# A change to a kernel

A Trainium2 kernel in raw Bass. Each change is traced through the code before it is run; then its result is given, and at the end why.

## The inputs

From the reference program:

~~~python
kernel_name = 'mk_xattn_ffn_d2_seqx_r8_4cc5ed'
~~~

The reference program's inputs, by name, type and shape:

~~~text
x: float32 [32, 128, 128]
ctx_1024: float32 [32, 128, 128]
mask_BxSxS2_ik1: int32 [32, 128, 128]
L0_xattn_Wq: float32 [128, 128]
L0_xattn_Wk: float32 [128, 128]
L0_xattn_Wv: float32 [128, 128]
L0_xattn_Wo: float32 [128, 128]
L0_ffn_W1: float32 [512, 128]
L0_ffn_b1: float32 [512]
L0_ffn_W2: float32 [128, 512]
L0_ffn_b2: float32 [128]
L1_xattn_Wq: float32 [128, 128]
L1_xattn_bq: float32 [128]
L1_xattn_Wk: float32 [32, 128]
L1_xattn_bk: float32 [32]
L1_xattn_Wv: float32 [32, 128]
L1_xattn_bv: float32 [32]
L1_xattn_Wo: float32 [128, 128]
L1_xattn_bo: float32 [128]
L1_xattn_ln_g: float32 [128]
L1_xattn_ln_b: float32 [128]
L1_ffn_wg_red: float32 [16, 128]
L1_ffn_wg: float32 [8, 16]
L1_ffn_w1: float32 [8, 128, 512]
L1_ffn_b1: float32 [8, 512]
L1_ffn_w2: float32 [8, 512, 128]
L1_ffn_b2: float32 [8, 128]
~~~

## The kernel

This version passes the check below. Parts that the changes do not touch are left out, as marked.

~~~python
from contextlib import ExitStack
import numpy as np
import concourse.bass as bass
from concourse import mybir
ALU = mybir.AluOpType
ACT = mybir.ActivationFunctionType
AX = mybir.AxisListType
F32 = mybir.dt.float32
BF16 = mybir.dt.bfloat16
F16 = mybir.dt.float16
I32 = mybir.dt.int32
B, S, D = 32, 128, 128
HEADS, DK = 16, 8
KV1 = 4
FF = 512
FC = FF // 128
EXPERTS, GATE = 8, 16
# ... lines 18 to 20 left out
PAIRS = B // 2
BODY = 6
AHEAD = 8
START = -4
EARLY = 6
NB = (B - AHEAD) // BODY
# ... lines 27 to 29 left out
STRIDE = 8
MAXROW = SLOTS
TILE = 64
# ... lines 33 to 38 stand in the diff
RW = 2 * D + 4
SCORE_AT, TOKEN_AT = 2 * D, 2 * D + 1
TOKENS = B * S
# ... lines 42 to 45 left out
BIG_ROUND = 12582912.0
def build(nc, a, out):
    ctx = ExitStack()
    with ctx:
        def sb(name, shape, dt=F32):
            return ctx.enter_context(nc.sbuf_tensor(name, shape, dt))
        sems = {}
        def sem(name):
            if name not in sems:
                sems[name] = ctx.enter_context(nc.semaphore(name))
            return sems[name]
        def count(value):
            return max(value, 0) if isinstance(value, int) else value
        SCORE = ctx.enter_context(nc.psum_tensor("score", [128, 2, 512], F32))
        SCORET = ctx.enter_context(nc.psum_tensor("scoreT", [128, 2, 512], F32))
        bank = [SCORE[:, 0, :], SCORE[:, 1, :], SCORET[:, 0, :], SCORET[:, 1, :]]
        bank += [ctx.enter_context(nc.psum_tensor(f"bank{i}", [128, 512], F32)) for i in range(4, 8)]
# ... lines 63 to 68 left out
        XR = sb("XR", [128, B, RW])
        X = XR[:, :, D:2 * D]
        eye = sb("eye", [128, 128])
# ... lines 72 to 89 left out
        WG = sb("WG", [128, GATE])
        wgr = sb("wgr", [EXPERTS, GATE])
        M1 = sb("M1", [128, EXPERTS, FF])
        M2 = sb("M2", [128, EXPERTS, FC, 128])
        M2b = sb("M2b", [96, EXPERTS, 128])
        rank = sb("rank", [128, EXPERTS])
# ... lines 96 to 108 stand in the diff
        rest = [sb(f"rest{i}", [128, PAIR]) for i in range(2)]
        piece = [sb(f"piece{i}", [128, 3, PAIR], BF16) for i in range(2)]
        Qs = [sb(f"Qs{i}", [128, HEADS // 2, PAIR], BF16) for i in range(3)]
# ... lines 112 to 132 left out
        qred = sb("qred", [128, 2])
        qgam = sb("qgam", [128, 2])
# ... lines 135 to 155 left out
        wgs = sb("wgs", [EXPERTS, 2, GATE])
# ... lines 157 to 169 left out
        first = sb("first", [128, 3, EXPERTS + 1])
        blank = sb("blank", [128, EXPERTS, RW])
        zero = blank[:, 0, 0:2 * D]
# ... lines 173 to 179 left out
        before = sb("before", [128, 128], BF16)
# ... lines 181 to 205 left out
        X_CHUNKS = 4
        FIRST_LOADED, LOADED, EXPERTS_LOADED = 16 * len(first_loads), 16 * len(other_loads), 16 * len(expert_loads)
# ... lines 208 to 210 left out
        def run(step, t):
            body["i"] = t // BODY
            step(t, t % BODY)
# ... lines 214 to 220 stand in the diff
                body["i"] = i
# ... lines 222 to 228 stand in the diff
            with eng.Fori(1, (PAIRS - EARLY) // 2) as i:
                for b in range(2):
                    step(i * 2 + b, b)
            for p in range(PAIRS - EARLY, PAIRS):
                step(p, p % 2)
        def is_batch(t):
            return not isinstance(t, int) or 0 <= t < B
        def is_pair(p):
            return not isinstance(p, int) or 0 <= p < PAIRS
        def pair(k):
            return body["i"] * (BODY // 2) + k // 2
# ... lines 240 to 256 left out
        def _(sp):
            def load_x_chunk(c):
                w = B // X_CHUNKS
                sp.dma_start(X[:, c * w:(c + 1) * w, :], xd[:, c * w:(c + 1) * w, :]).then_inc(sem(f"x_loaded{c}"), 16)
# ... lines 261 to 263 left out
            def attention(L):
# ... lines 265 to 303 left out
                def step(t, j):
                    if j % 2 == 0:
                        stack_q(j + 4)
                    else:
                        stack_k(j + 3)
                        load_ctx(j + 7)
                        if L:
                            load_adj(j + 5)
                    max_rows(t + 1, j + 1)
# ... lines 313 to 318 left out
                        sp.dma_start(dst, src).then_inc(sem("weights_loaded"), 16)
# ... lines 320 to 327 left out
            sp.dma_start(rows_d[0:DUMMIES * 128, 0:2 * D].rearrange("(n p) w -> p n w", p=128),
                         zero.unsqueeze(1).broadcast_to([128, DUMMIES, 2 * D])).then_inc(sem("rows_blank"), 16)
            sp.dma_start(rows_d[0:DUMMIES * 128, 2 * D:RW], a["tails"][0:DUMMIES * 128]).then_inc(sem("rows_blank"), 16)
# ... lines 331 to 335 left out
            for e in range(EXPERTS):
                row = sp.value_load(ends[0:1, e:e + 1], min_val=0, max_val=(EXPERTS + 1) * REGION - 128)
                sp.dma_start(rows_d[bass.ds(row, 128), :], blank[:, e, :]).then_inc(sem("rows_blank"), 16)
            def first_row(j):
                return sp.value_load(base[0:1, bass.ds(j, 1)], min_val=0, max_val=(EXPERTS + 1) * REGION - 128)
            def load_xn(j, r, row):
                sp.wait_ge(sem("b_transposed"), count(j - TURNS + 1))
                sp.dma_start(XA[r], rows_d[bass.ds(row, 128), 0:D]).then_inc(sem(f"xa_loaded{r}"), 16)
            def load_x(j, r, row):
                sp.wait_ge(sem("b_y_ready"), count(j - TURNS + 1))
                sp.wait_ge(sem("b_numbered"), count(j - TURNS + 1))
                sp.dma_start(XB[r], rows_d[bass.ds(row, 128), D:RW]).then_inc(sem(f"xb_loaded{r}"), 16)
# ... lines 348 to 352 left out
            def step(j, r, turn):
                if body["entered"]:
                    rows[(r + 1) % TURNS], rows[(r + 2) % TURNS] = first_row(j + 1), first_row(j + 2)
                    body["entered"] = False
                if not isinstance(j, int) or j + TURNS < BLOCKS:
                    rows[r] = first_row(j + TURNS)
                    load_xn(j + TURNS, r, rows[r])
                if not isinstance(j, int) or 0 <= j + 1 < BLOCKS:
                    load_x(j + 1, (r + 1) % TURNS, rows[(r + 1) % TURNS])
            block_loop(sp, step, -TURNS, BLOCKS)
        @block.tensor
# ... lines 364 to 376 stand in the diff
                m = n_kv * DK
                NORM = (2, 4)[L]
                WQ, WK, WV, WO = ((W0[:, 0, :], W0[:, 2, :], W0[:, 4, :], W0[:, 5, :]) if L == 0 else
                                  (W1Q[:], W1K[:], W1V[:], W1O[:]))
                def xn_transposes(k, t):
                    p = pair(k)
                    if is_pair(p):
                        pe.wait_ge(sem("xn_ready"), 2 * (p + P0) + 2)
# ... lines 385 to 440 left out
                    pe.wait_ge(sem("maxima"), count(2 * (t + T0) + half))
# ... lines 442 to 480 left out
                def pv(t, half, k):
# ... lines 482 to 487 left out
                    for r in range(2):
                        c = half * 2 + r
                        for i in range(HQ):
                            at = (packed_head(c, i) if L == 0 else c) * VCOL - r * HALF
# ... lines 492 to 533 left out
                def step(t, j):
                    scores(t + 2, 0, j + 2)
                    pv(t - 1, 1, j - 1)
                    scoresT(t, 0, j)
                    max_transpose(t + 1)
                    out_transpose(t - 2)
                    project(j, 0)
                    regroup(t - 1, j - 1)
                    project(j, 1)
                    scoresT(t, 1, j)
                    scores(t + 2, 1, j + 2)
                    pv(t, 0, j)
                    out_project(t - 2)
                    if j % 2 == 0:
                        project_v(j + 4, t)
                    else:
                        xn_transposes(j + 7, t)
                return step
            def ffn(early):
# ... lines 553 to 569 left out
                def down(p, b):
                    pe.wait_ge(sem("f_relu"), FC * (p + 1))
                    for h in range(2):
                        pe.wait_ge(sem("f_added"), count(2 * p + h - 1))
                        for c in range(FC):
                            mm = nc.tensor.matmul(bank[(4, 7)[h]][:, 0:128], hT[:, b, c, h * S:(h + 1) * S], F2[:, c, :],
                                                  start=(c == 0), stop=(c == FC - 1))
                        mm.then_inc(sem("f_down"), 1)
                def step(p, b):
                    transposes(p + 2, b)
                    up(p + 1, 1 - b)
                    down(p, b)
                    run_early(early, p)
# ... lines 583 to 588 stand in the diff
            def gate():
                G = B // 4
                def transposes(g):
# ... lines 592 to 594 left out
                    for h in range(4):
                        mm = nc.tensor.transpose(bank[g % 2][:, h * S:(h + 1) * S], XR[:, 4 * g + h, 0:D], eye[:])
# ... lines 597 to 636 left out
                nc.tensor.matmul(bank[6][:, 0:EXPERTS], onesb[:], sums[:, G - 1, :], start=True, stop=True).then_inc(sem("counted"), 1)
            def experts():
                def step(j, r, turn):
                    n1, n2 = (r + 1) % TURNS, (r + 2) % TURNS
                    if not isinstance(j, int) or j + 2 < BLOCKS:
                        pe.wait_ge(sem(f"xa_loaded{n2}"), 16 * (turn + (r + 2) // TURNS))
                        pe.wait_ge(sem("b_xT_ready"), count(j + 2))
                        nc.tensor.transpose(bank[0][:, 0:128], XA[n2], eye[:]).then_inc(sem("b_transposed"), 1)
# ... lines 645 to 652 left out
                    if not isinstance(j, int) or 0 <= j < BLOCKS:
# ... lines 654 to 658 left out
                        for c in range(FC):
                            mm = nc.tensor.matmul(bank[4 + r][:, 0:D], bhT[r][:, c * 128:(c + 1) * 128],
                                                  M2[:, bass.ds(e, 1), c:c + 1, :].rearrange("p o c n -> p (o c n)"),
                                                  start=False, stop=(c == FC - 1))
                        mm.then_inc(sem("b_down"), 1)
                pe.wait_ge(sem("biases_cut"), 1)
                block_loop(pe, step, -2, BLOCKS)
            step = attention(0)
# ... lines 667 to 676 stand in the diff
        @block.scalar
        def _(act):
            act.wait_ge(sem("ones_set"), 1)
            nc.scalar.activation(warm[:], ones[:, 0:1], ACT.Exp).then_inc(sem("warm"), 1)
            def attention(L):
                T0, P0 = L * B, L * PAIRS
                def evac_xnT(k):
                    p = pair(k)
                    if is_pair(p):
# ... lines 686 to 715 left out
                def exps(t, half):
                    if is_batch(t):
                        act.wait_ge(sem("scoresT_ready"), 2 * (t + T0) + half + 1)
                        act.wait_ge(sem("pv_done"), count(2 * (t + T0) + half - 1))
                        nc.scalar.activation(P32[:, half * 2:half * 2 + 2, :], SCORET[:], ACT.Exp, scale=SCALE).then_inc(sem("exp_done"), 1)
# ... lines 721 to 725 left out
                def evac_max(t, k):
                    if is_batch(t):
# ... lines 728 to 730 left out
                        act.wait_ge(sem(f"max_rows{L}{k % 2}"), count(16 * pair(k)))
                        nc.scalar.copy(negpT[k % 2][:], MAXT).then_inc(sem("negmaxT_ready"), 1)
                def evac_out(t):
                    if is_batch(t):
# ... lines 735 to 738 left out
                        else:
                            nc.scalar.activation(oT[:], OUTT, ACT.Identity, bias=cols[:, 3:4], scale=cols[:, 2:3]
                                                 ).then_inc(sem("outT_ready"), 1)
# ... lines 742 to 752 stand in the diff
                    exps(t, 0)
                    evac_max(t + 1, j + 1)
                    evac_out(t - 2)
                    if j % 2 == 0:
                        high(j + 4, 1)
                    else:
                        high(j + 5, 0)
                    exps(t, 1)
                    if L:
                        if j % 2 == 0:
                            whole(j + 6, 0)
                        else:
                            whole(j + 5, 1)
                    if L == 0 and j % 2 == 0:
                        values(j + 4)
                    if j % 2 == 0:
                        normalise(j + 8)
                    else:
                        evac_xnT(j + 7)
                return step
            def ffn(early):
                def evac_xnT(p, b):
                    if is_pair(p):
                        act.wait_ge(sem("f_transposed"), p + 1)
                        act.wait_ge(sem("f_up"), count(2 * (p - 1)))
                        nc.scalar.copy(fxnT[:, b, :], bank[b][:, 0:PAIR]).then_inc(sem("f_xnT_ready"), 1)
                def relus(p, b):
                    if is_pair(p):
                        for c in range(FC):
                            act.wait_ge(sem("f_up"), 2 * p + c // 2 + 1)
                            act.wait_ge(sem("f_down"), count(2 * (p - 1)))
                            nc.scalar.activation(hT[:, b, c, :], bank[2 + c // 2][:, c % 2 * PAIR:(c % 2 + 1) * PAIR], ACT.Relu,
                                                 bias=F1b[:, c:c + 1]).then_inc(sem("f_relu"), 1)
                def step(p, b):
                    evac_xnT(p + 2, b)
                    relus(p + 1, 1 - b)
                    run_early(early, p)
                evac_xnT(0, 0)
                evac_xnT(1, 1)
                relus(0, 0)
                pair_loop(act, step)
            def gate():
# ... lines 795 to 801 left out
                for g in range(G + 4):
# ... lines 803 to 812 left out
                    if 1 <= g <= G:
                        act.wait_ge(sem("m_reduced"), g)
                        act.wait_ge(sem("m_logits"), count(g - 2))
                        nc.scalar.copy(xrT[(g - 1) % 2][:], bank[2 + (g - 1) % 2][0:GATE, :]).then_inc(sem("m_reduced_read"), 1)
            def experts():
                def step(j, r, turn):
                    n1, n2 = (r + 1) % TURNS, (r + 2) % TURNS
                    if not isinstance(j, int) or j + 2 < BLOCKS:
                        act.wait_ge(sem("b_transposed"), count(j + 3))
                        nc.scalar.copy(bxT[n2], bank[0][:, 0:128]).then_inc(sem("b_xT_ready"), 1)
                    if not isinstance(j, int) or 0 <= j + 1 < BLOCKS:
                        act.wait_ge(sem("b_up"), count(j + 2))
                        for c in range(FC):
                            ins = nc.scalar.activation(bhT[n1][:, c * 128:(c + 1) * 128], bank[1 + n1][:, c * 128:(c + 1) * 128],
                                                       ACT.Gelu, bias=b1e[n1][:, c:c + 1])
                        ins.then_inc(sem("b_gelu"), 1)
# ... lines 829 to 833 left out
            act.wait_ge(sem("weights_loaded"), LOADED)
            body_loop(act, step, START)
            early = attention(1)
# ... lines 837 to 841 left out
        def _(pool):
            nc.gpsimd.memset(powers[:, 0:4], -0.5).then_inc(sem("powers_set"), 1)
            nc.gpsimd.memset(powers[:, 4:5], 0.5).then_inc(sem("powers_set"), 1)
            nc.gpsimd.memset(powers[:, 5:9], LN_EPS).then_inc(sem("powers_set"), 1)
# ... lines 846 to 851 left out
            def rstd_of(name, index, n, mv_, rs_, depth=1):
                pool.wait_ge(sem(name + "_stats"), count(2 * n * (index + 1)))
                pool.wait_ge(sem(name), count(n * (index + 1 - depth)))
# ... lines 855 to 860 stand in the diff
                    p = pair(k)
                    if is_pair(p):
                        nm = "qk"[which]
                        pool.wait_ge(sem(f"{nm}_rotated"), 2 * p + 2)
                        pool.wait_ge(sem(f"{nm}_pieces"), count(3 * (p + P0)))
                        nc.gpsimd.tensor_tensor(full[which][:], rotA[which][:], rotB[which][:], ALU.add).then_inc(sem(f"{nm}_full"), 1)
                def cut(k, which):
                    p = pair(k)
                    if is_pair(p):
# ... lines 870 to 873 left out
                        nc.gpsimd.tensor_tensor(pc[0:m, 1, :], f, h, ALU.subtract).then_inc(sem(f"{nm}_pieces"), 1)
                        nc.gpsimd.tensor_tensor(r, f, h, ALU.subtract).then_inc(sem(f"{nm}_pieces"), 1)
                        pool.wait_ge(sem(f"{nm}_pieces"), 3 * (p + P0) + 2)
                        nc.gpsimd.tensor_tensor(pc[0:m, 2, :], r, pc[0:m, 1, :], ALU.subtract).then_inc(sem(f"{nm}_pieces"), 1)
                def split_max(t, k):
                    if is_batch(t):
                        nm = negmax[:, k % 2]
                        pool.wait_ge(sem("maxima"), 2 * (t + T0) + 2)
                        pool.wait_ge(sem("negmax_transposed"), count(t + T0))
                        nc.gpsimd.tensor_tensor(negp[:, :, 0, :], nm, zero[:, 0:HEADS].rearrange("p (r h) -> p r h", r=2), ALU.add).then_inc(sem("negmax_split"), 1)
                        pool.wait_ge(sem("negmax_split"), 4 * (t + T0) + 1)
                        nc.gpsimd.tensor_tensor(negrest[:], nm, negp[:, :, 0, :], ALU.subtract).then_inc(sem("negmax_split"), 1)
                        nc.gpsimd.tensor_tensor(negp[:, :, 1, :], nm, negp[:, :, 0, :], ALU.subtract).then_inc(sem("negmax_split"), 1)
                        pool.wait_ge(sem("negmax_split"), 4 * (t + T0) + 3)
                        nc.gpsimd.tensor_tensor(negp[:, :, 2, :], negrest[:], negp[:, :, 1, :], ALU.subtract).then_inc(sem("negmax_split"), 1)
                def out_rstd(t):
                    if is_batch(t):
                        pool.wait_ge(sem("out_norm1"), 4 * t + 4)
                        pool.wait_ge(sem("out_centred"), count(t))
# ... lines 893 to 903 stand in the diff
                        pool.wait_ge(sem("xn_ready"), 2 * (p + P0) + 2)
                        x = X[:, 2 * p:2 * p + 2, :] if isinstance(p, int) else X[:, bass.ds(p * 2, 2), :]
                        nc.gpsimd.tensor_tensor(x, x, rowsb[:, 1:2, :].broadcast_to([128, 2, 128]), ALU.add).then_inc(sem("x_biased"), 1)
                def step(t, j):
                    split_max(t + 1, j + 1)
                    k, which = (j + 4, 1) if j % 2 == 0 else (j + 5, 0)
# ... lines 910 to 932 stand in the diff
                    rstd_of("f_xn_ready", p, 2, fmv[:, b], frstd[:, b], 2)
            def ffn_bias(p):
                if is_pair(p):
                    pool.wait_ge(sem("f_xn_ready"), 2 * p + 2)
                    x = X[:, 2 * p:2 * p + 2, :] if isinstance(p, int) else X[:, bass.ds(p * 2, 2), :]
                    nc.gpsimd.tensor_tensor(x, x, rowsb[:, 2:3, :].broadcast_to([128, 2, 128]), ALU.add).then_inc(sem("f_biased"), 1)
# ... lines 939 to 951 stand in the diff
            pool.wait_ge(sem("m_rstd"), 1)
            nc.gpsimd.tensor_tensor(mrstd[:], mrstd[:], powers[:, 0:1].broadcast_to([128, B]), ALU.pow).then_inc(sem("m_rstd"), 1)
            pool.wait_ge(sem("tokens_numbered"), 1)
            for t in range(B):
# ... lines 956 to 958 left out
                nc.gpsimd.indirect_dma_start(out=rows_d, out_offset=bass.IndirectOffsetOnAxis(ap=sloti[:, t:t + 1], axis=0),
                                             in_=XR[:, t, :], in_offset=None).then_inc(sem("scattered"), 16)
            def step(j, r, turn):
                pool.wait_ge(sem(f"xb_loaded{r}"), 16 * turn)
                pool.wait_ge(sem(f"gone_out{r}"), count(16 * (turn - 1)))
                pool.sem_inc(sem("numbering"), 1)
                nc.gpsimd.tensor_copy(by[r].bitcast(I32)[:, D:D + 1], XB[r].bitcast(I32)[:, TOKEN_AT - D:TOKEN_AT - D + 1]
                                      ).then_inc(sem("b_numbered"), 1)
                pool.wait_ge(sem("b_numbered"), count(j + 1))
                pool.wait_ge(sem("b_y_ready"), count(j + 1))
                pool.sem_inc(sem("going_out"), 1)
                at_ = by[r].bitcast(I32)[:, D:D + 1]
                nc.gpsimd.indirect_dma_start(out=out, out_offset=bass.IndirectOffsetOnAxis(ap=at_, axis=0),
                                             in_=by[r][:, 0:D], in_offset=None).then_inc(sem(f"gone_out{r}"), 16)
# ... lines 973 to 976 left out
        def _(dve):
# ... lines 978 to 980 left out
            nc.vector.memset(first[:], 0.0).then_inc(sem("ones_set"), 1)
# ... lines 982 to 986 left out
            nc.vector.memset(first[0:1, 2, EXPERTS:EXPERTS + 1], -128.0 * B).then_inc(sem("ones_set"), 1)
            dve.wait_ge(sem("ones_set"), 7)
            def norm_stats(name, index, n, src, st_, mv_):
                for i in range(n):
                    nc.vector.bn_stats(st_[:, i, :], src(i)).then_inc(sem(name + "_stats"), 1)
                dve.wait_ge(sem(name + "_stats"), index * 2 * n + n)
                dve.sem_inc(sem("stats_seen"), 1)
                for i in range(n):
                    nc.vector.bn_aggr(mv_[:, i, :], st_[:, i, :]).then_inc(sem(name + "_stats"), 1)
            def norm_apply(name, index, n, src, mv_, rs_, dst):
                dve.wait_ge(sem(name + "_rstd"), count(2 * (index + 1)))
                for i in range(n):
                    nc.vector.tensor_scalar(dst(i), src(i), mv_[:, i, 0:1], rs_[:, i:i + 1], ALU.subtract, ALU.mult
                                            ).then_inc(sem(name), 1)
            def attention(L):
                T0, P0 = L * B, L * PAIRS
                n_kv = (HEADS, KV1)[L]
                NORM = (2, 4)[L]
                def x_of(p):
# ... lines 1006 to 1016 stand in the diff
                        return
                    nm = "qk"[which]
                    dve.wait_ge(sem(f"{nm}_projected"), p + P0 + 1)
                    dve.wait_ge(sem(f"{nm}_full"), count(p + P0))
                    for tab, dst, off in ((cosT, rotA, 0), (sinT, rotB, PAIR)):
                        ins = nc.vector.tensor_tensor(
                            dst[which][:].rearrange("p (b s) -> p b s", b=2),
                            QK[:, off:off + PAIR].rearrange("p (b s) -> p b s", b=2),
                            tab[:].unsqueeze(1).broadcast_to([128, 2, 128]), ALU.mult)
                        ins.then_inc(sem(f"{nm}_rotated"), 1)
                def values(k):
                    p, j = pair(k), k % BODY
                    if is_pair(p):
# ... lines 1030 to 1033 left out
                        bias = rowsb[:, 0, 0:m].rearrange("p (h d) -> p h d", d=DK).unsqueeze(1).broadcast_to([128, 2, n_kv, DK])
                        src = VAL.rearrange("p (b n) -> p b n", b=2)[:, :, 0:m].rearrange("p b (h d) -> p b h d", d=DK)
                        nc.vector.tensor_tensor(v, src, bias, ALU.add).then_inc(sem("v_ready"), 1)
# ... lines 1037 to 1046 left out
                def maxima(t, half, k):
                    if is_batch(t):
                        dve.wait_ge(sem("scores_ready"), 2 * (t + T0) + half + 1)
                        dve.wait_ge(sem("negmax_split"), count(4 * (t + T0) - 4))
                        nc.vector.tensor_reduce(negmax[:, k % 2, :, half * HQ:(half + 1) * HQ],
                                                SCORE[:].rearrange("p r (h k) -> p r h k", h=HQ),
                                                AX.X, ALU.max, negate=True).then_inc(sem("maxima"), 1)
                headed = HEADED.rearrange("p (h e) -> p h e", e=HALF)
                def denominators(t):
                    if is_batch(t):
                        dve.wait_ge(sem("headed"), t + T0 + 1)
                        nc.vector.reciprocal(rden[:], headed[:, :, DK:VW].rearrange("p h o -> p (h o)")).then_inc(sem(f"out_norm{L}"), 1)
                def norm_out(t):
                    if is_batch(t):
# ... lines 1061 to 1063 left out
                        nc.vector.tensor_tensor(onorm[:].rearrange("p (h d) -> p h d", d=DK), headed[:, :, 0:DK],
                                                rden[:].unsqueeze(2).broadcast_to([128, HEADS, DK]), ALU.mult).then_inc(sem(f"out_norm{L}"), 1)
                def out_stats(t):
                    if is_batch(t):
                        dve.wait_ge(sem(f"out_norm{L}"), NORM * t + 2)
                        nc.vector.bn_stats(ostat[:], onorm[:]).then_inc(sem(f"out_norm{L}"), 1)
                        dve.wait_ge(sem(f"out_norm{L}"), NORM * t + 3)
                        dve.sem_inc(sem("stats_seen"), 1)
                        nc.vector.bn_aggr(omv[:], ostat[:]).then_inc(sem(f"out_norm{L}"), 1)
# ... lines 1073 to 1080 left out
                def add_out(t, k):
                    if is_batch(t):
# ... lines 1083 to 1085 left out
                        x = X[:, t, :] if isinstance(t, int) else X[:, bass.ds(t, 1), :].rearrange("p o d -> p (o d)")
                        nc.vector.tensor_tensor(x, x, OUTP, ALU.add).then_inc(sem("attn_added"), 1)
                def tile_stats(t):
                    if is_batch(t):
                        dve.wait_ge(sem("attn_added"), t + T0 + 1)
                        x = X[:, t, :] if isinstance(t, int) else X[:, bass.ds(t, 1), :].rearrange("p o d -> p (o d)")
                        st = mstats[:, t, :] if isinstance(t, int) else mstats[:, bass.ds(t, 1), :].rearrange("p o d -> p (o d)")
                        nc.vector.bn_stats(st, x).then_inc(sem("m_stats"), 1)
# ... lines 1094 to 1102 stand in the diff
                    norm_out(t - 1)
                    if L == 0:
                        if j % 2 == 0:
                            rotate(j + 6, 0)
                        else:
                            rotate(j + 5, 1)
                    else:
                        out_stats(t - 1)
                    maxima(t + 2, 1, j + 2)
                    if L:
                        tile_stats(t - 3)
                        centre_out(t - 1)
                return step
            def ffn(early):
                def x_of(p):
                    if isinstance(p, int):
                        return lambda i: X[:, 2 * p + i, :]
                    return lambda i: X[:, bass.ds(p * 2 + i, 1), :].rearrange("p o d -> p (o d)")
                def stats_of(p, b):
                    if is_pair(p):
                        norm_stats("f_xn_ready", p, 2, x_of(p), fstats[:, b], fmv[:, b])
                def normalise(p, b):
                    if is_pair(p):
                        dve.wait_ge(sem("f_transposed"), count(p - 1))
                        norm_apply("f_xn_ready", p, 2, x_of(p), fmv[:, b], frstd[:, b], lambda i: fxn[:, b, i, :])
                def add(p):
                    dve.wait_ge(sem("f_biased"), p + 1)
                    for h in range(2):
# ... lines 1131 to 1147 stand in the diff
                dve.wait_ge(sem("attn_added"), 2 * B)
                dve.wait_ge(sem("m_stats"), B)
                for t in range(B):
                    nc.vector.bn_aggr(mmv[:, t, :], mstats[:, t, :]).then_inc(sem("m_stats"), 1)
                dve.wait_ge(sem("m_stats"), 2 * B)
                dve.wait_ge(sem("m_rstd"), 2)
                nc.vector.scalar_tensor_tensor(mshift[:], mmv[:, :, 0], -1.0, mrstd[:], ALU.mult, ALU.mult).then_inc(sem("m_shifted"), 1)
                per = [128, 4, EXPERTS]
                ranks = rank[:].unsqueeze(1).broadcast_to(per)
                def choose(g):
                    tiles = slice(4 * g, 4 * g + 4)
                    src = bank[4 + g % 2][:, 0:4 * EXPERTS].rearrange("p (h e) -> p h e", h=4)
                    dve.wait_ge(sem("m_logits"), g + 1)
                    nc.vector.tensor_reduce(top[:, 0, tiles], src, AX.X, ALU.max, negate=True).then_inc(sem("topped"), 1)
# ... lines 1162 to 1165 left out
                    nc.vector.scalar_tensor_tensor(cand[:, tiles, :], lg[:, tiles, :], 0.0, ranks, ALU.is_ge, ALU.mult).then_inc(sem("topped"), 1)
                    dve.wait_ge(sem("topped"), 3 * g + 2)
                    nc.vector.tensor_reduce(top[:, 1, tiles], cand[:, tiles, :], AX.X, ALU.max).then_inc(sem("topped"), 1)
# ... lines 1169 to 1175 left out
                def place_of(g):
                    tiles = slice(4 * g, 4 * g + 4)
                    dve.wait_ge(sem("gate_exp"), g + 1)
                    nc.vector.tensor_reduce(top[:, 2, tiles], ex[:, tiles, :], AX.X, ALU.add).then_inc(sem("gate_summed"), 1)
                    dve.wait_ge(sem("ranked"), g + 1)
                    nc.vector.tensor_tensor(product[:, tiles, :], bank[6 + g % 2][:, 0:4 * EXPERTS].rearrange("p (t e) -> p t e", e=EXPERTS),
                                            chosen[:, tiles, :], ALU.mult).then_inc(sem("ranks_read"), 1)
                    dve.wait_ge(sem("gate_summed"), g + 1)
                    dve.wait_ge(sem("tokens_numbered"), 1)
                    nc.vector.reciprocal(XR[:, tiles, SCORE_AT], top[:, 2, tiles]).then_inc(sem("scored"), 1)
                    dve.wait_ge(sem("ranks_read"), g + 1)
                    nc.vector.tensor_reduce(order[:, tiles], product[:, tiles, :], AX.X, ALU.add).then_inc(sem("ordered"), 1)
# ... lines 1188 to 1217 left out
                nc.vector.scalar_tensor_tensor(first[0:1, 2, 0:EXPERTS], first[0:1, 0, 0:EXPERTS], -128.0, first[0:1, 2, 0:EXPERTS],
                                               ALU.mult, ALU.add).then_inc(sem("placing"), 1)
                nc.vector.tensor_reduce(place[:, 0, :], past[:, 0], AX.X, ALU.add).then_inc(sem("placing"), 1)
                dve.wait_ge(sem("placing"), 8)
                nc.vector.tensor_scalar(expert[:], place[:, 0, :], float(EXPERTS - 1), None, ALU.min).then_inc(sem("placing"), 1)
                nc.vector.tensor_tensor(steps[:], first[0:1, 2, 1:EXPERTS + 1], first[0:1, 2, 0:EXPERTS], ALU.subtract).then_inc(sem("placing"), 1)
                dve.wait_ge(sem("placing"), 10)
                nc.vector.tensor_tensor(past[:, 1], past[:, 0], steps[:].unsqueeze(1).broadcast_to(over), ALU.mult).then_inc(sem("placing"), 1)
                dve.wait_ge(sem("placing"), 11)
                nc.vector.tensor_reduce(place[:, 1, :], past[:, 1], AX.X, ALU.add).then_inc(sem("placing"), 1)
                dve.wait_ge(sem("placing"), 12)
                nc.vector.scalar_tensor_tensor(place[:, 2, :], blk[:], 128.0, place[:, 1, :], ALU.mult, ALU.add).then_inc(sem("placing"), 1)
                dve.wait_ge(sem("placing"), 13)
                nc.vector.tensor_scalar(base[:], place[:, 2, :], float(EXPERTS * REGION), None, ALU.add).then_inc(sem("expert_ready"), 1)
            def experts():
                def step(j, r, turn):
                    n2 = (r + 2) % TURNS
                    if not isinstance(j, int) or 0 <= j + 2 < BLOCKS:
                        e = dve.value_load(expert[0:1, bass.ds(j + 2, 1)], min_val=0, max_val=EXPERTS - 1)
                        nc.vector.tensor_copy(b1e[n2], M1b[:, bass.ds(e, 1), :].rearrange("p o c -> p (o c)")).then_inc(sem("b_bias"), 1)
                        nc.vector.tensor_copy(W1e[n2], M1[:, bass.ds(e, 1), :].rearrange("p o n -> p (o n)")).then_inc(sem("b_picked"), 1)
                    if not isinstance(j, int) or 0 <= j < BLOCKS:
                        dve.wait_ge(sem("b_down"), count(j + 1))
                        dve.wait_ge(sem(f"xb_loaded{r}"), 16 * turn)
                        dve.wait_ge(sem(f"gone_out{r}"), count(16 * (turn - 1)))
                        nc.vector.scalar_tensor_tensor(by[r][:, 0:D], bank[4 + r][:, 0:D], XB[r][:, SCORE_AT - D:SCORE_AT - D + 1],
                                                       XB[r][:, 0:D], ALU.mult, ALU.add).then_inc(sem("b_y_ready"), 1)
# ... lines 1245 to 1251 left out
                nc.vector.tensor_tensor(brest[:], M2b[:], bpieces[:], ALU.subtract).then_inc(sem("bias_cut"), 1)
                dve.wait_ge(sem("bias_cut"), 6)
                nc.vector.tensor_copy(bpieces[32:64], brest[32:64]).then_inc(sem("bias_cut"), 1)
                nc.vector.tensor_copy(bpieces[64:96], brest[64:96]).then_inc(sem("bias_cut"), 1)
                dve.wait_ge(sem("bias_cut"), 8)
                nc.vector.tensor_tensor(brest[64:96], brest[64:96], bpieces[64:96], ALU.subtract).then_inc(sem("bias_cut"), 1)
# ... lines 1258 to 1289 stand in the diff
            dve.wait_ge(sem("gate_unit"), 2)
            dve.wait_ge(sem("gate_norm"), 1)
            nc.vector.tensor_scalar(wgn[:, 2:3], wgn[:, 1:2], 1e-4, None, ALU.max).then_inc(sem("gate_unit"), 1)
            dve.wait_ge(sem("gate_unit"), 3)
# ... lines 1294 to 1304 stand in the diff
def rope_tables():
    inv = (1.0 / np.power(np.float32(10000.0), np.arange(0, DK, 2, dtype=np.float32) / np.float32(DK))).astype(np.float32)
    f = np.outer(np.arange(S, dtype=np.float32), inv).astype(np.float32)
# ... lines 1308 to 1370 left out
~~~

## The check

Each version is built for the chip and then run in the instruction-level simulator with its race detector on. The run must end, and the outputs must be finite and agree with the reference within bounds. A version can fail by a data race, a semaphore race, a deadlock, NaN or inf, wrong values, a read of memory that it has not written, or a refusal by the build. The simulator fills memory that was never written with NaN and refuses most reads of bytes that still belong to an earlier tile. The race detector takes semaphore waits and drains, with what follows from them, as order. Queue order serves between TensorE's matmuls and transposes, except in the row-tile case below; on another engine it does not order a compute instruction's write after an earlier compute instruction's read, whatever the distance. It also counts as data races, when nothing orders them, two engines on one PSUM bank and 32-partition quadrant, reads included; two matmuls from different row tiles of one tiling mode into one bank and quadrant; and two Pool instructions in which different Q7 cores both read or both write the same 16 partitions, the cores being counted from each operand's start partition. A wait on an engine's compute instruction covers its earlier compute instructions. Most reads of SBUF or PSUM bytes last written under another tensor's name are refused, padding included.

## Change 1, to the kernel above

~~~diff
--- before.py
+++ after.py
@@ -33,6 +33,7 @@
 VW = DK + 1
 VCOL = 32
 HALF = VCOL // 2
+GROUPS = ((0, 2), (2, 8), (8, 16), (16, 24), (24, 32))
 SCALE = float(1.0 / np.sqrt(np.float32(DK)))
 MASKED = -float(2.0 ** 100)
 LN_EPS = 1e-5
@@ -96,13 +97,13 @@
         ctxT = [sb(f"ctxT{i}", [128, PAIR]) for i in range(3)]
         adj = [sb(f"adj{i}", [128, 2, 128], I32) for i in range(3)]
         mask = sb("mask", [128, BODY, 128], BF16)
-        stats = sb("stats", [128, 2, 6])
-        mv = sb("mv", [128, 2, 2])
-        rstd = sb("rstd", [128, 2])
+        xst = sb("xst", [128, B, 6])
+        xmv = sb("xmv", [128, B, 2])
+        xrs = sb("xrs", [128, B])
         powers = sb("powers", [128, 9])
         xn = sb("xn", [128, 2, 128])
         xnT = sb("xnT", [128, PAIR])
-        shift = sb("shift", [128, 2])
+        xsh = sb("xsh", [128, B])
         rotA = [sb(f"rotA{i}", [128, PAIR]) for i in range(2)]
         rotB = [sb(f"rotB{i}", [128, PAIR]) for i in range(2)]
         full = [sb(f"full{i}", [128, PAIR]) for i in range(2)]
@@ -214,7 +215,7 @@
         def run_early(step, p):
             if isinstance(p, int) and p >= PAIRS - EARLY:
                 run(step, p - (PAIRS - EARLY) - AHEAD)
-        def body_loop(eng, step, first=-AHEAD):
+        def body_loop(eng, step, first=-AHEAD, before=None):
             for t in range(first, BODY):
                 run(step, t)
             with eng.Fori(1, NB) as i:
@@ -222,7 +223,12 @@
                 for j in range(BODY):
                     step(i * BODY + j, j)
             for t in range(NB * BODY, B + 3):
+                if before and t in before:
+                    before[t]()
                 run(step, t)
+        def every_pair(step):
+            for p in range(PAIRS):
+                step(p, p % 2)
         def pair_loop(eng, step):
             for p in range(2):
                 step(p, p)
@@ -364,13 +370,10 @@
         def _(pe):
             pe.wait_ge(sem("first_loaded"), FIRST_LOADED)
             def quantize_sums():
+                pe.wait_ge(sem("maxima"), 2 * B)
                 for i in range(2):
                     pe.wait_ge(sem("abs_summed"), count(i + 1))
                     nc.tensor.matmul(bank[i][:, 0:1], ones[:], qred[:, i:i + 1], start=True, stop=True).then_inc(sem("abs_total"), 1)
-                pe.wait_ge(sem("gate_unit"), count(5))
-                nc.tensor.transpose(bank[2][0:GATE, 0:EXPERTS], wgs[:, 1, :], eye[0:EXPERTS, 0:EXPERTS]).then_inc(sem("gate_T"), 1)
-                pe.wait_ge(sem("quantized"), 2)
-                pe.wait_ge(sem("gate_unitT"), 1)
             def attention(L):
                 T0, P0 = L * B, L * PAIRS
                 n_kv = (HEADS, KV1)[L]
@@ -583,6 +586,7 @@
                 pe.wait_ge(sem("attn_added"), B)
                 transposes(0, 0)
                 transposes(1, 1)
+                pe.wait_ge(sem("quantized"), 2)
                 up(0, 0)
                 pair_loop(pe, step)
                 pe.wait_ge(sem("f_added"), 2 * PAIRS)
@@ -667,10 +671,12 @@
             for t in range(-AHEAD, START):
                 run(step, t)
             pe.wait_ge(sem("weights_loaded"), LOADED)
-            quantize_sums()
-            body_loop(pe, step, START)
+            body_loop(pe, step, START, {B: quantize_sums})
             early = attention(1)
             ffn(early)
+            pe.wait_ge(sem("gate_unit"), 5)
+            nc.tensor.transpose(bank[2][0:GATE, 0:EXPERTS], wgs[:, 1, :], eye[0:EXPERTS, 0:EXPERTS]).then_inc(sem("gate_T"), 1)
+            pe.wait_ge(sem("gate_unitT"), 1)
             body_loop(pe, early, EARLY - AHEAD)
             gate()
             experts()
@@ -742,11 +748,16 @@
                 def normalise(k):
                     p = pair(k)
                     if is_pair(p):
-                        act.wait_ge(sem("shifted"), 2 * (p + P0) + 2)
+                        if L == 0:
+                            group = next(g for g, (_, end) in enumerate(GROUPS) if 2 * p < end) if isinstance(p, int) else len(GROUPS) - 1
+                            act.wait_ge(sem("shifted0"), 2 * group + 2)
+                        else:
+                            act.wait_ge(sem("shifted1"), p + 1)
                         act.wait_ge(sem("xn_transposed"), count(p + P0))
                         for i in range(2):
                             x = X[:, 2 * p + i, :] if isinstance(p, int) else X[:, bass.ds(p * 2 + i, 1), :].rearrange("p o d -> p (o d)")
-                            nc.scalar.activation(xn[:, i, :], x, ACT.Identity, bias=shift[:, i:i + 1], scale=rstd[:, i:i + 1]
+                            at = slice(2 * p + i, 2 * p + i + 1) if isinstance(p, int) else bass.ds(p * 2 + i, 1)
+                            nc.scalar.activation(xn[:, i, :], x, ACT.Identity, bias=xsh[:, at], scale=xrs[:, at]
                                                  ).then_inc(sem("xn_ready"), 1)
                 def step(t, j):
                     evac_outs(t - 1)
@@ -855,6 +866,20 @@
                 nc.gpsimd.tensor_tensor(rs_, mv_[:, :, 1:2].rearrange("p n o -> p (n o)"), powers[:, 5:5 + n], ALU.add).then_inc(sem(name + "_rstd"), 1)
                 pool.wait_ge(sem(name + "_rstd"), 2 * index + 1)
                 nc.gpsimd.tensor_tensor(rs_, rs_, powers[:, 0:n], ALU.pow).then_inc(sem(name + "_rstd"), 1)
+            def x_shift(name, tiles, n, index):
+                nc.gpsimd.tensor_tensor(xrs[:, tiles], xmv[:, tiles, 1], powers[:, 5:6].broadcast_to([128, n]), ALU.add
+                                        ).then_inc(sem(name + "_rstd"), 1)
+                pool.wait_ge(sem(name + "_rstd"), 3 * index + 1)
+                nc.gpsimd.tensor_tensor(xrs[:, tiles], xrs[:, tiles], powers[:, 0:1].broadcast_to([128, n]), ALU.pow
+                                        ).then_inc(sem(name + "_rstd"), 1)
+                pool.wait_ge(sem(name + "_rstd"), 3 * index + 2)
+                nc.gpsimd.tensor_tensor(xsh[:, tiles], xmv[:, tiles, 0], xrs[:, tiles], ALU.mult).then_inc(sem(name + "_rstd"), 1)
+                pool.wait_ge(sem(name + "_rstd"), 3 * index + 3)
+                nc.gpsimd.tensor_tensor(xsh[:, tiles], zero[:, 0:n], xsh[:, tiles], ALU.subtract).then_inc(sem(name), 2)
+            def x_group(g):
+                lo, end = GROUPS[g]
+                pool.wait_ge(sem("x0_stats"), 2 * end)
+                x_shift("shifted0", slice(lo, end), end - lo, g)
             def attention(L):
                 T0, P0 = L * B, L * PAIRS
                 def whole(k, which):
@@ -893,11 +918,6 @@
                         nc.gpsimd.tensor_tensor(orstd[:], omv[:, 1:2], powers[:, 5:6], ALU.add).then_inc(sem("out_rstd"), 1)
                         pool.wait_ge(sem("out_rstd"), 2 * t + 1)
                         nc.gpsimd.tensor_tensor(orstd[:], orstd[:], powers[:, 0:1], ALU.pow).then_inc(sem("out_rstd"), 1)
-                def shift_of(p):
-                    pool.wait_ge(sem("xn_ready_rstd"), 2 * (p + P0) + 2)
-                    nc.gpsimd.tensor_tensor(shift[:], mv[:, :, 0], rstd[:], ALU.mult).then_inc(sem("shifted"), 1)
-                    pool.wait_ge(sem("shifted"), 2 * (p + P0) + 1)
-                    nc.gpsimd.tensor_tensor(shift[:], zero[:, 0:2], shift[:], ALU.subtract).then_inc(sem("shifted"), 1)
                 def add_bias(k):
                     p = pair(k)
                     if is_pair(p):
@@ -910,23 +930,24 @@
                     if L == 0:
                         whole(k, which)
                     cut(k, which)
-                    if j % 2 == 0 and is_pair(pair(j + 8)):
-                        rstd_of("xn_ready", pair(j + 8) + P0, 2, mv, rstd[:])
-                        shift_of(pair(j + 8))
                     if L and j % 2 == 0:
                         add_bias(j + 6)
                     if L:
                         out_rstd(t - 1)
                 return step
             step = attention(0)
-            run(step, -AHEAD)
+            x_group(0)
             for i in range(3):
                 nc.gpsimd.memset(Qs[i][:], 0.0).then_inc(sem("stacks_cleared"), 1)
-            for t in range(-AHEAD + 1, START):
+            for t in range(-AHEAD, START):
+                if t > -AHEAD:
+                    x_group(t + AHEAD)
                 run(step, t)
+            for g in range(START + AHEAD, len(GROUPS)):
+                x_group(g)
+            body_loop(pool, step, START)
             pool.wait_ge(sem("gate_unit"), 2)
             nc.gpsimd.tensor_tensor(wgn[:, 1:2], wgn[:, 0:1], powers[0:EXPERTS, 4:5], ALU.pow).then_inc(sem("gate_norm"), 1)
-            body_loop(pool, step, START)
             early = attention(1)
             def ffn_rstd(p, b):
                 if is_pair(p):
@@ -939,13 +960,16 @@
             def ffn_step(p, b):
                 ffn_rstd(p + 4, b)
                 ffn_bias(p + 2)
+                if b == 1:
+                    pool.wait_ge(sem("x1_stats"), 4 * p + 4)
+                    x_shift("shifted1", slice(2 * p - 2, 2 * p + 2), 4, p // 2)
                 run_early(early, p)
             pool.wait_ge(sem("weights_loaded"), LOADED)
             for p in range(4):
                 ffn_rstd(p, p % 2)
             ffn_bias(0)
             ffn_bias(1)
-            pair_loop(pool, ffn_step)
+            every_pair(ffn_step)
             body_loop(pool, early, EARLY - AHEAD)
             pool.wait_ge(sem("m_stats"), 2 * B)
             nc.gpsimd.tensor_tensor(mrstd[:], mmv[:, :, 1], powers[:, 5:6].broadcast_to([128, B]), ALU.add).then_inc(sem("m_rstd"), 1)
@@ -1006,11 +1030,6 @@
                     if isinstance(p, int):
                         return lambda i: X[:, 2 * p + i, :]
                     return lambda i: X[:, bass.ds(p * 2 + i, 1), :].rearrange("p o d -> p (o d)")
-                def x_stats(k):
-                    p = pair(k)
-                    if is_pair(p):
-                        dve.wait_ge(sem("xn_ready"), count(2 * (p + P0)))
-                        norm_stats("xn_ready", p + P0, 2, x_of(p), stats, mv)
                 def rotate(k, which):
                     p = pair(k)
                     if not is_pair(p):
@@ -1094,9 +1113,7 @@
                 def step(t, j):
                     add_out(t - 3, j - 3)
                     maxima(t + 2, 0, j + 2)
-                    if j % 2 == 0:
-                        x_stats(j + 8)
-                    elif L:
+                    if L and j % 2 == 1:
                         values(j + 3)
                         make_mask(j + 3)
                     denominators(t - 1)
@@ -1131,17 +1148,25 @@
                         dve.wait_ge(sem("f_down"), 2 * p + h + 1)
                         x = x_of(p)(h)
                         nc.vector.tensor_tensor(x, x, bank[(4, 7)[h]][:, 0:128], ALU.add).then_inc(sem("f_added"), 1)
+                def x_stats(p):
+                    dve.wait_ge(sem("f_added"), 2 * p + 2)
+                    for t in range(2 * p, 2 * p + 2):
+                        nc.vector.bn_stats(xst[:, t, :], X[:, t, :]).then_inc(sem("x1_stats"), 1)
+                    dve.wait_ge(sem("x1_stats"), 4 * p + 2)
+                    for t in range(2 * p, 2 * p + 2):
+                        nc.vector.bn_aggr(xmv[:, t, :], xst[:, t, :]).then_inc(sem("x1_stats"), 1)
                 def step(p, b):
                     stats_of(p + 4, b)
                     normalise(p + 3, 1 - b)
                     add(p)
+                    x_stats(p)
                     run_early(early, p)
                 dve.wait_ge(sem("attn_added"), B)
                 stats_of(0, 0)
                 for p in range(3):
                     stats_of(p + 1, (p + 1) % 2)
                     normalise(p, p % 2)
-                pair_loop(dve, step)
+                every_pair(step)
                 dve.wait_ge(sem("f_added"), 2 * PAIRS)
             def gate():
                 G = B // 4
@@ -1258,32 +1283,44 @@
                 dve.wait_ge(sem("bias_cut"), 9)
                 nc.vector.tensor_copy(bpieces[64:96], brest[64:96]).then_inc(sem("biases_cut"), 1)
                 block_loop(dve, step, -2, BLOCKS)
+            def x_group(g):
+                lo, end = GROUPS[g]
+                dve.wait_ge(sem(f"x_loaded{lo // (B // X_CHUNKS)}"), 16)
+                for t in range(lo, end):
+                    nc.vector.bn_stats(xst[:, t, :], X[:, t, :]).then_inc(sem("x0_stats"), 1)
+                dve.wait_ge(sem("x0_stats"), lo + end)
+                for t in range(lo, end):
+                    nc.vector.bn_aggr(xmv[:, t, :], xst[:, t, :]).then_inc(sem("x0_stats"), 1)
             step = attention(0)
-            dve.wait_ge(sem("x_loaded0"), 16)
-            run(step, -AHEAD)
+            x_group(0)
             for i in range(3):
                 nc.vector.memset(Ks[i][:], 1.0).then_inc(sem("stacks_cleared"), 1)
             dve.wait_ge(sem("first_loaded"), FIRST_LOADED)
-            for t in range(-AHEAD + 1, START):
+            for t in range(-AHEAD, START):
+                if t > -AHEAD:
+                    x_group(t + AHEAD)
                 run(step, t)
-            dve.wait_ge(sem("weights_loaded"), LOADED)
+            for g in range(START + AHEAD, len(GROUPS)):
+                x_group(g)
             dve.wait_ge(sem("zeros_set"), 1)
-            for c in range(1, X_CHUNKS):
-                dve.wait_ge(sem(f"x_loaded{c}"), 16)
             FW = (F1[:], F2[:].rearrange("p c n -> p (c n)"))
-            for i, w in enumerate(FW):
-                nc.vector.tensor_reduce(qred[:, i:i + 1], w, AX.X, ALU.add, apply_absolute_value=True).then_inc(sem("abs_summed"), 1)
-            for i, w in enumerate(FW):
-                dve.wait_ge(sem("abs_total"), i + 1)
-                nc.vector.tensor_scalar(qgam[:, i:i + 1], bank[i][:, 0:1], 1.0 / (FF * D), 1e-5, ALU.mult, ALU.add).then_inc(sem(f"quant{i}"), 1)
-                dve.wait_ge(sem(f"quant{i}"), 1)
-                nc.vector.reciprocal(qred[:, i:i + 1], qgam[:, i:i + 1]).then_inc(sem(f"quant{i}"), 1)
-                dve.wait_ge(sem(f"quant{i}"), 2)
-                nc.vector.tensor_scalar(w, w, qred[:, i:i + 1], 1.0, ALU.mult, ALU.min).then_inc(sem(f"quant{i}"), 1)
-                dve.wait_ge(sem(f"quant{i}"), 3)
-                nc.vector.tensor_scalar(w, w, -1.0, BIG_ROUND, ALU.max, ALU.add).then_inc(sem(f"quant{i}"), 1)
-                dve.wait_ge(sem(f"quant{i}"), 4)
-                nc.vector.tensor_scalar(w, w, BIG_ROUND, None, ALU.subtract).then_inc(sem("quantized"), 1)
+            def sum_weights():
+                dve.wait_ge(sem("weights_loaded"), LOADED)
+                for i, w in enumerate(FW):
+                    nc.vector.tensor_reduce(qred[:, i:i + 1], w, AX.X, ALU.add, apply_absolute_value=True).then_inc(sem("abs_summed"), 1)
+            def quantize():
+                for i, w in enumerate(FW):
+                    dve.wait_ge(sem("abs_total"), i + 1)
+                    nc.vector.tensor_scalar(qgam[:, i:i + 1], bank[i][:, 0:1], 1.0 / (FF * D), 1e-5, ALU.mult, ALU.add).then_inc(sem(f"quant{i}"), 1)
+                    dve.wait_ge(sem(f"quant{i}"), 1)
+                    nc.vector.reciprocal(qred[:, i:i + 1], qgam[:, i:i + 1]).then_inc(sem(f"quant{i}"), 1)
+                    dve.wait_ge(sem(f"quant{i}"), 2)
+                    nc.vector.tensor_scalar(w, w, qred[:, i:i + 1], 1.0, ALU.mult, ALU.min).then_inc(sem(f"quant{i}"), 1)
+                    dve.wait_ge(sem(f"quant{i}"), 3)
+                    nc.vector.tensor_scalar(w, w, -1.0, BIG_ROUND, ALU.max, ALU.add).then_inc(sem(f"quant{i}"), 1)
+                    dve.wait_ge(sem(f"quant{i}"), 4)
+                    nc.vector.tensor_scalar(w, w, BIG_ROUND, None, ALU.subtract).then_inc(sem("quantized"), 1)
+            body_loop(dve, step, START, {B - 1: sum_weights, B: quantize})
             nc.vector.tensor_tensor(wgs[:, 0, :], wgr[:], wgr[:], ALU.mult).then_inc(sem("gate_unit"), 1)
             dve.wait_ge(sem("gate_unit"), 1)
             nc.vector.tensor_reduce(wgn[:, 0:1], wgs[:, 0, :], AX.X, ALU.add).then_inc(sem("gate_unit"), 1)
@@ -1294,11 +1331,10 @@
             nc.vector.reciprocal(wgn[:, 0:1], wgn[:, 2:3]).then_inc(sem("gate_unit"), 1)
             dve.wait_ge(sem("gate_unit"), 4)
             nc.vector.tensor_scalar(wgs[:, 1, :], wgr[:], wgn[:, 0:1], None, ALU.mult).then_inc(sem("gate_unit"), 1)
+            early = attention(1)
+            ffn(early)
             dve.wait_ge(sem("gate_T"), 1)
             nc.vector.tensor_copy(wgT[:], bank[2][0:GATE, 0:EXPERTS]).then_inc(sem("gate_unitT"), 1)
-            body_loop(dve, step, START)
-            early = attention(1)
-            ffn(early)
             body_loop(dve, early, EARLY - AHEAD)
             gate()
             experts()
~~~

### Trace

1. The diff in order:
   - `GROUPS` is added.
   - `stats/mv/rstd/shift` become per-tile `xst/xmv/xrs/xsh`.
   - `body_loop` gains `before`, and `every_pair` is new.
   - PE `quantize_sums` (banks 0, 1) moves to t=32. The gate transpose (bank 2) moves after `ffn`, and `quantized` is waited before `up(0, 0)`.
   - ACT `normalise` waits on `shifted0` or `shifted1` and indexes `xsh/xrs`.
   - Pool gains `x_shift` and `x_group`, loses `rstd_of/shift_of` for x, and moves `gate_norm` after its body.
   - DVE loses `x_stats(k)` and gains `x_group` and FFN `x_stats(p)`. `sum_weights` goes to t=31, `quantize` to t=32, and the `wgT` copy after `ffn`.

2. Space and names. `xst` is 768 B, `xmv` 256, `xrs` 128 and `xsh` 128, against 80 B removed, so growth is 1200 B per partition. The total cannot be formed. The parameter `before` hides the SBUF tensor `before` only inside `body_loop`, which never uses that tensor.

3. DVE counts for layer 0. Group (0,2) adds 2 stats, waits `lo + end` = 2, adds 2 aggregates and ends at 4. Group (2,8) reaches 10 = 2+8 and ends at 16. Group (24,32) starts at 48, waits 56 and ends at 64. Pool waits `2 * end` = 4, 16, 32, 48, 64. The counts agree. `lo // 8` gives chunks 0, 0, 1, 2, 3, which contain their groups.

4. Pool chain. The add raises `shifted0_rstd` to 3g+1, the pow to 3g+2 and the mult to 3g+3. Each is waited before its result is read, and the in-place subtract waits 3g+3. The last op adds 2 to `shifted0`, so group g ends at 2g+2. `zero[:, 0:n]` reaches 8 columns where the old first use read 2. The lines that set `zero` are left out, but the old first step (t=-8, k=12, pair 0) read it at the same place, and `split_max` reads 16 columns. Is an engine increment of 2 legal? The Trainium skill's overview lists compute semaphores as incrementing by 1, though it shows no builder check. This stays a small risk.

5. ACT waits in layer 0. t=-8 is pair 0, group 0, wait 2. t=-6 is pair 1, tile 2, group 1, wait 4. t=0 is pair 4, tile 8, group 2, wait 6. In the Fori the group is 4 and the wait 10, reached before Pool's body. Every tile read is covered by its group. The X bytes come from DMA, which DVE waits on before `x0_stats`; Pool waits that, and ACT waits Pool.

6. Could the earlier `x_loaded1` wait at t=-6 deadlock? SP's chunk issue lines are left out. In the old program DVE waited all chunks before its `gate_unit` and body, and Pool waited `gate_unit` 2 before its body. SP's steps -8 to -5 stack only pairs -2 and -1, and `stack_q` of pair 0 is at t=-4, which needs Pool's body. The chunks therefore had to be issued before anything that needs DVE beyond these steps. DVE `rotate` of pair 0 at t=-6 needs ACT with `shifted0` at 2, already given by group 0. Pool's `whole` at t=-5 needs that rotate, and DVE's group 3 follows it. No cycle appears.

7. DVE now enters the body without `weights_loaded`. Does layer 0 read late loads there? `rotate` already ran at t=-6 before the old wait, so `cosT/sinT` are early loads. `values` for L=0 is on ACT, which still waits LOADED. F1, F2 and `wgr` are touched only after `sum_weights` waits.

8. Quantizing at the tail. The tail is t=24..34. DVE's last maxima is at t=29 (batch 31), giving 64. DVE sums before step 31. PE waits `maxima` 64 before writing banks 0 and 1 at t=32, where `scores(34)` does not exist. DVE reads each bank after `abs_total` i+1. PE next writes banks 0 and 1 in `ffn` after `attn_added` B, whose last increment is DVE's step 34, later than those reads. Writing `qred[:, i]` follows PE's read of it, and PE's own wait on `abs_summed` covers the reduce's read of `w`. PE holds at `quantized` 2 before `up`. No bank is touched by two engines without order here.

9. Gate move. DVE computes `gate_unit` 1 and 2 after its body, Pool answers `gate_norm` after its own, and DVE reaches 5. PE finishes `ffn` with `f_added` 32, so ACT's reads of bank 2 are behind it. It transposes and waits `gate_unitT`. DVE copies after its `ffn`. PE's `scoresT` into bank 2 begins only at t=0, and early steps stop at -3. This closes.

10. Layer 1 counts. For pair p, `x1_stats` goes 4p, then 4p+2 (waited), then 4p+4. Pool at p=1 waits 8 and handles tiles 0 to 4, index 0, `shifted1`=2. At p=15 it waits 64, handles tiles 28 to 32, index 7, and reaches 16. ACT waits p+1: pair 0 asks 1, pair 2 asks 3 and gets 4, pair 15 asks 16.

11. FFN cycle? DVE step p+1 needs rstd of p+4 (Pool step p, before the new wait) and `f_biased` p+2 (Pool step p-1 for `add(p+1)`, read by `f_biased >= p + 2`). Pool's new wait in step p needs only DVE step p, whose `add(p)` needs Pool step p-2. The order is acyclic. The early steps follow the shift on Pool and `x_stats` on DVE.

12. Reuse across layers. `bn_stats` overwrites `xst` after layer 0 aggregates read it; DVE's own `f_added` wait covers them. Pool's old reads of `xmv` are covered by later Pool semaphores that DVE waits. ACT's last read of `xsh` in layer 0 feeds xnT, projections and `attn_added` 32, behind FFN. In layer 1 `add_bias` still waits `xn_ready`, after ACT reads X.

13. Operand legality. In the Fori, `bias=xsh[:, at]` and `scale=xrs[:, at]` become [128,1] pointers at a register address, where all printed scalar pointers before were static. The ScalarE page in the Trainium skill admits [128,1] pointer operands for both; the Trainium skill does not say whether their address may be in a register. The `tensor_copy` into `b1e` before its use as bias hints at caution but proves nothing. The shape and dtype fit.

14. Weighing. All counts, bank handovers and reuses close. The riskiest new access is the dynamic `xsh/xrs` pair read by ACT, closed for data by `act.wait_ge(sem("shifted0"), 2 * group + 2)` and `shifted1` p+1. What remains is a possible build refusal for the register-addressed scalars or the increment of 2. The printed lines point to a pass.

Verdict before the run: it passes the check (chance of passing: 73 in 100).

### Result

The version passed the check. It also gave the right result on a Trainium2 chip.

## Why change 1 passed

A near version deadlocked:

~~~text
DeadlockException: Deadlock detected!
simulate(): machine quiescent with 8 timeline(s) still parked — deadlock:
  The program has branches, so an instruction said to be still to come may never run.
  Core 0: ACT is stuck at I-7587 (EventSemaphore, just before kernel.py:760): shifted1 (Sem216) is 16 and must be >= 17. Everything found on this core that adds to it has run; PL I-8718 (TensorTensor, kernel.py:879) is the last in program order.
[cut]
~~~

From that version to this one:

~~~diff
--- before.py
+++ after.py
@@ -753,5 +753,5 @@
                             act.wait_ge(sem("shifted0"), 2 * group + 2)
                         else:
-                            act.wait_ge(sem("shifted1"), p // 2 * 2 + 2 if isinstance(p, int) else p + 2)
+                            act.wait_ge(sem("shifted1"), p + 1)
                         act.wait_ge(sem("xn_transposed"), count(p + P0))
                         for i in range(2):
@@ -868,14 +868,13 @@
                 nc.gpsimd.tensor_tensor(rs_, rs_, powers[:, 0:n], ALU.pow).then_inc(sem(name + "_rstd"), 1)
             def x_shift(name, tiles, n, index):
-                pool.wait_ge(sem(name), 2 * index)
                 nc.gpsimd.tensor_tensor(xrs[:, tiles], xmv[:, tiles, 1], powers[:, 5:6].broadcast_to([128, n]), ALU.add
                                         ).then_inc(sem(name + "_rstd"), 1)
-                pool.wait_ge(sem(name + "_rstd"), 2 * index + 1)
+                pool.wait_ge(sem(name + "_rstd"), 3 * index + 1)
                 nc.gpsimd.tensor_tensor(xrs[:, tiles], xrs[:, tiles], powers[:, 0:1].broadcast_to([128, n]), ALU.pow
                                         ).then_inc(sem(name + "_rstd"), 1)
-                pool.wait_ge(sem(name + "_rstd"), 2 * index + 2)
-                nc.gpsimd.tensor_tensor(xsh[:, tiles], xmv[:, tiles, 0], xrs[:, tiles], ALU.mult).then_inc(sem(name), 1)
-                pool.wait_ge(sem(name), 2 * index + 1)
-                nc.gpsimd.tensor_tensor(xsh[:, tiles], zero[:, 0:n], xsh[:, tiles], ALU.subtract).then_inc(sem(name), 1)
+                pool.wait_ge(sem(name + "_rstd"), 3 * index + 2)
+                nc.gpsimd.tensor_tensor(xsh[:, tiles], xmv[:, tiles, 0], xrs[:, tiles], ALU.mult).then_inc(sem(name + "_rstd"), 1)
+                pool.wait_ge(sem(name + "_rstd"), 3 * index + 3)
+                nc.gpsimd.tensor_tensor(xsh[:, tiles], zero[:, 0:n], xsh[:, tiles], ALU.subtract).then_inc(sem(name), 2)
             def x_group(g):
                 lo, end = GROUPS[g]
~~~

The riskiest place is ACT's layer 1 wait, where `p` may be a register value. Pool gives `shifted1` 2 for every two pairs, 8 groups in all, so its last value is 16.

In the near version the register form was `p + 2`. ACT's `Fori` ends at i=3, where `normalise(j + 8)` at j=4 gives `pair` = 9 + 6 = 15 and a wait for 17. The message shows exactly this: "shifted1 (Sem216) is 16 and must be >= 17", with everything that adds to it already run.

`act.wait_ge(sem("shifted1"), p + 1)` asks 16 for pair 15. Taken alone, it guards even pairs only together with the second hunk. There the mult counts on `name + "_rstd"`, and only the final subtract adds 2 to `shifted1`. Pair 2 asks 3, the count goes straight from 2 to 4, and the negated `xsh` is finished.

With the near version's two increments of 1, the mult alone would bring the count to 3, before the subtract. That mixture was not run.

The rule, from the code and the message: a wait must not exceed the total of the increments, and, where it alone orders the read, must be met only by increments that show the last write that it guards complete, such as that write's own or that of a later compute instruction of that engine.

The trace in hindsight. The forecast was right. Steps 4 and 10 decided it: "the last op adds 2", "pair 2 asks 3 and gets 4", "pair 15 asks 16".

Step 6 is false in "`stack_q` of pair 0 is at t=-4, which needs Pool's body". The q cut of pair 0 is `cut(j + 5, 0)` at t=-5 with j=1 (pair -3 + 3 = 0), before Pool's body. The step's inference about the chunks does hang on this: Pool's `cut` at t=-5 now comes after `x_group(3)`, which needs the third chunk through DVE, so a chunk issued by SP only after `stack_q` of pair 0 would close a cycle that the old program did not have. The printed lines do not exclude that; the run shows that no cycle exists. That step also rested on SP lines left out.

The result settles both open doubts. The register-addressed `bias` and `scale` of step 13 build and work. So does the increment of 2 of step 4, although the Trainium skill's overview says that compute semaphores increment by 1.

To carry over. When producers move to groups and a consumer's wait is a formula in a register loop index, evaluate it at the last index against the total of the increments, and at each index inside a group against every intermediate value the semaphore can hold.
